# Spin attention block followed by a two-choice routed expert layer

A Trainium2 kernel in raw Bass, and a series of changes to it. Each change is traced through the code, then its result is given.

The kernel normalises two batches of tokens, forms spin vectors, runs softmax attention over them with a global row, and sends tokens to two experts each through DRAM slots. Four score banks of 512 columns cover N = 2048 tokens, so TB = 16, CB = 4, NCH = 8 and NP = 8. The PE writes eight PSUM banks: `S` (four), `T` (two, used alternately for transposes), `O` and `M`; for spin products, energies and what passes through `T`, ACT takes a high part and DVE subtracts it to get the low part. Each engine runs its own program, and counted semaphores such as `t_fill`, `t_hi`, `t_lo` and `m_fill`, `m_hi`, `m_lo` hand each bank from writer to readers and back. Attention works in pairs of query tiles, with `values` accumulating in `O`, `out_T` copying it out and `turn_back` transposing it back.

## The inputs

The reference program's inputs, by name, type and shape:

~~~text
L0_attn_x: float32 [2, 2048, 128]
L0_attn_W_spin: float32 [128, 128]
L0_attn_b_spin: float32 [128]
L0_attn_W_global: float32 [128, 128]
L0_attn_W_J: float32 [128, 128]
L0_attn_beta: float32 [1]
L0_ffn_Wg: float32 [16, 128]
L0_ffn_bg: float32 [16]
L0_ffn_Wgu: float32 [16, 128, 256]
L0_ffn_bgu: float32 [16, 256]
L0_ffn_Wd: float32 [16, 128, 128]
L0_ffn_bd: float32 [16, 128]
~~~

## The kernel

This version passes the check below. Parts that the changes do not touch are left out, as marked.

~~~python
from contextlib import ExitStack
import concourse.bass as bass
from concourse import mybir
F32 = mybir.dt.float32
F32R = mybir.dt.float32r
BF16 = mybir.dt.bfloat16
U32 = mybir.dt.uint32
I32 = mybir.dt.int32
ALU = mybir.AluOpType
ACT = mybir.ActivationFunctionType
AX = mybir.AxisListType
P = 128
EPS = 1e-5
LIMIT = 7.0
ALPHA = 1.702
def build(nc, x, W_spin, b_spin, W_global, W_J, beta, Wg, bg, Wgu, bgu, Wd, bd, out):
    NB, N, D = x.shape
    NE, _, F2 = Wgu.shape
    F = F2 // 2
    assert D == P and F == P and N % 512 == 0
    TB = N // P
    NT = NB * TB
    CB = TB // 4
    NCH = NT // 4
    NP = TB // 2
    NSLOT_TILES = 2 * NT + NE
    NG = NSLOT_TILES // 4
    WC = F2 + D
    SCALE = 1.0 / float(D) ** 0.5
    BIG = 3.0e38
    ROUTED_BY = 3
    SCATTER_STEP = 6
    assert NSLOT_TILES % 8 == 0 and NB == 2 and NE * NT == 512
    x_v = x.rearrange("b (p t) d -> b p t d", p=P)
    out_v = out.rearrange("b (p t) d -> b p t d", p=P)
    slots_x = nc.dram_tensor("slots_x", [NSLOT_TILES * P, D], F32, kind="Internal").ap()
    slots_y = nc.dram_tensor("slots_y", [NSLOT_TILES * P, D], F32, kind="Internal").ap()
    part = nc.dram_tensor("part", [P, TB, D], F32, kind="Internal").ap()
    bias_parts = nc.dram_tensor("bias_parts", [2, NE, WC], F32, kind="Internal").ap()
    slots_x_v = slots_x.rearrange("(s p) d -> p s d", p=P)
    slots_y_v = slots_y.rearrange("(s p) d -> p s d", p=P)
    with ExitStack() as ctx:
        def sb(name, shape, dt=F32):
            return ctx.enter_context(nc.sbuf_tensor(name, shape, dt))
        def ps(name, shape):
            return ctx.enter_context(nc.psum_tensor(name, shape, F32))
        def sem(name):
            return ctx.enter_context(nc.semaphore(name))
# ... lines 49 to 80 left out
        shift = sb("shift", [P, NT])
        epsc = sb("epsc", [P, 1])
        msum = sb("msum", [P, CB + 1])
        mx4 = sb("mx4", [P, 2, 4])
        nmax = sb("nmax", [P, 2])
        dn = sb("dn", [P, NT, 4])
        den = sb("den", [P, 2])
        rden = sb("rden", [P, 2])
        iot = sb("iot", [P, NSLOT_TILES], I32)
        w12 = sb("w12", [P, 2, NT])
        posu = sb("posu", [P, 2, NT], U32)
        ends = sb("ends", [P, NE])
        count_of = sb("count_of", [1, NSLOT_TILES])
        eid = sb("eid", [1, NSLOT_TILES], I32)
        pTh_flat, pTl_flat = (w[:].rearrange("p a b -> p (a b)") for w in (pTh, pTl))
        def part_slot(k):
            return tuple(w[:, 512 * k:512 * k + 512].rearrange("p (a b) -> p a b", a=4) for w in (pTh_flat, pTl_flat))
        xT = [part_slot(k) for k in range(4)]
        gT = [part_slot(2), part_slot(3)]
        b_hl = tuple(w[0:NE, 2048:2048 + WC] for w in (pTh_flat, pTl_flat))
        xb_last = gu_sb[:, 0, 0].rearrange("p (a d) -> p a d", a=4)[:, 0:2]
        rb_last = gu_sb[:, 0, 0].rearrange("p (a d) -> p a d", a=4)[:, 2:4]
        mk = rb[:].rearrange("p a b -> p (a b)").rearrange("p (k t) -> p k t", t=NT)
        bufs = [gu_sb[:, a, c] for a in range(2) for c in range(2)]
        bufs += [xy[:, a].rearrange("p b d -> p (b d)") for a in range(4)]
        LOGIT, KEY, OH1, OH2, TOT, INC = (w.rearrange("p (t e) -> p t e", t=NT) for w in bufs[0:6])
        MASK = bufs[6].rearrange("p (e t) -> p e t", e=NE)
        small = bufs[7][:, 0:6 * NE].rearrange("p (k e) -> p k e", e=NE)
        rev, j128 = bufs[7][:, 6 * NE:7 * NE], bufs[7][:, 7 * NE:7 * NE + NT]
        w4_st = gu_sb[:, 0].rearrange("p a n -> p (a n)")[:, 0:4 * P].rearrange("p (a n) -> p a n", a=4)
        b_st = gu_sb[0:NE, 1].rearrange("p a n -> p (a n)")[:, 0:WC]
        b_ad = th[0:NE, 0:WC]
        S = ps("S", [P, 4, 512])
        T = ps("T", [P, 2, 512])
        O = ps("O", [P, 512])
        M = ps("M", [P, 512])
        def spin_bank(c):
            return (M[:], S[:, 0], S[:, 1], M[:])[c]
        ld_x = [sem(f"ld_x{c}") for c in range(NCH)]
        ld_w, ld_b = sem("ld_w"), sem("ld_b")
        ld_gu, ld_d = sem("ld_gu"), sem("ld_d")
        consts = sem("consts")
        route_consts = sem("route_consts")
        zeroed = sem("zeroed")
        dchain = sem("dchain")
        rstd_in, rstd_mid = sem("rstd_in"), sem("rstd_mid")
        rstd_ready = sem("rstd_ready")
        xn_ready = [sem("xn_ready0"), sem("xn_ready1")]
        wt_turned, wt_hi, wt_done = sem("wt_turned"), sem("wt_hi"), sem("wt_done")
        t_fill, t_hi, t_lo = sem("t_fill"), sem("t_hi"), sem("t_lo")
        m_fill, m_hi, m_lo = sem("m_fill"), sem("m_hi"), sem("m_lo")
        xT_used = sem("xT_used")
        log_done = sem("log_done")
        mean_ready, g_done, g_ready = sem("mean_ready"), sem("g_done"), sem("g_ready")
        dlt, exp_dlt = sem("dlt"), sem("exp_dlt")
        eid_ready = sem("eid_ready")
        log_out = sem("log_out")
        oh_ready, rank_fill, rank_out, routed = sem("oh_ready"), sem("rank_fill"), sem("rank_out"), sem("routed")
        w_hi, w_lo = sem("w_hi"), sem("w_lo")
        b_adj, b_hi, b_lo = sem("b_adj"), sem("b_hi"), sem("b_lo")
        wb_clear, b_out, b_in = sem("wb_clear"), sem("b_out"), sem("b_in")
        score_done = sem("score_done")
        max4 = sem("max4")
        max_ready = sem("max_ready")
        exp_done = sem("exp_done")
        e_fill, e_hi, e_lo = sem("e_fill"), sem("e_hi"), sem("e_lo")
        pv_done, oT_ready, back_done = sem("pv_done"), sem("oT_ready"), sem("back_done")
        den_ready, pre_ready, tanh_ready = sem("den_ready"), sem("pre_ready"), sem("tanh_ready")
        sg_half, sg_ready = sem("sg_half"), sem("sg_ready")
        xb_in, xb_out, base_ready, fin_ready = sem("xb_in"), sem("xb_out"), sem("base_ready"), sem("fin_ready")
        rb_in, rb_out, rb_ready = sem("rb_in"), sem("rb_out"), sem("rb_ready")
        gat_last = sem("gat_last")
        last_in = sem("last_in")
        scat = sem("scat")
        gat_a, gat_b = sem("gat_a"), sem("gat_b")
        ffn_half = sem("ffn_half")
        xg_in = [sem("xg_in0"), sem("xg_in1")]
        y_out = [sem("y_out0"), sem("y_out1")]
        gu_done, gate_ready, up_ready, au_ready = sem("gu_done"), sem("gate_ready"), sem("up_ready"), sem("au_ready")
        th_ready, ga_ready, y_done, y_ready = sem("th_ready"), sem("ga_ready"), sem("y_done"), sem("y_ready")
        T_PRO = [0, 0]
        n = NCH + CB
        T_ATT = [n, 0]
        n += 4 * TB
        T_PRO[1] = n
        n += 2 * CB
        T_MOE = n
        n += 2 * NG
        T_ATT[1] = n
        M_PRO = [0, CB]
        def rows_fill(g):
            return T_MOE + (g if isinstance(g, int) and g < 2 else 2 * g - 2)
        def gated_fill(g):
            if isinstance(g, int) and g >= NG - 2:
                return T_MOE + g + NG
            return T_MOE + 2 * g + 3
        def bc(ap, shape, at):
            return ap.unsqueeze(at).broadcast_to(shape)
        block = ctx.enter_context(nc.Block())
        @block.sync
        def _(sp):
            with nc.allow_non_contiguous_dma(reason="small vectors"):
                def load_x(c):
                    b, t = c // CB, 4 * (c % CB)
                    sp.dma_start(xn[:, 4 * c:4 * c + 4], x_v[b][:, t:t + 4]).then_inc(ld_x[c], 16)
                load_x(0)
                load_x(1)
                sp.dma_start(w4_st[:, 0], W_spin).then_inc(ld_w, 16)
                sp.dma_start(w4_st[:, 1], W_J).then_inc(ld_w, 16)
                sp.dma_start(w4_st[:, 2], W_global).then_inc(ld_w, 16)
                sp.dma_start(w4_st[0:NE, 3], Wg).then_inc(ld_w, 16)
                sp.dma_start(bspin[:], b_spin.unsqueeze(1)).then_inc(ld_w, 16)
                sp.dma_start(betac[:], beta.partition_broadcast(P)).then_inc(ld_w, 16)
                sp.dma_start(bgr[:], bg.partition_broadcast(P)).then_inc(ld_w, 16)
                load_x(2)
                load_x(3)
                sp.dma_start(b_st[:, 0:F2], bgu).then_inc(ld_b, 16)
                sp.dma_start(b_st[:, F2:WC], bd).then_inc(ld_b, 16)
                for c in range(CB, NCH):
                    load_x(c)
                sp.dma_start(wl[:, :, F2:WC].bitcast(F32), Wd.rearrange("e k n -> k e n")).then_inc(ld_d, 16)
# ... lines 202 to 234 left out
                for k in range(NP):
# ... lines 236 to 242 left out
                    sp.wait_ge(rb_ready, k + 1)
                    sp.dma_start(out_v[0][:, 2 * k:2 * k + 2], rb_last if last else rb[:]).then_inc(rb_out, 16)
                    sp.wait_ge(fin_ready, k + 1 + NP)
                    sp.dma_start(out_v[1][:, 2 * k:2 * k + 2], xb_last if last else xb[:]).then_inc(xb_out, 16)
                sp.wait_ge(xb_out, 2 * NP * 16)
                sp.wait_ge(rb_out, NP * 16)
        @block.gpsimd
        def _(pool):
# ... lines 251 to 270 left out
            def cut_weights(k):
                part = slice(k * NE // 4, (k + 1) * NE // 4)
                nc.gpsimd.tensor_copy(wh[:, part], wl[:, part].bitcast(F32)).then_inc(w_hi, 1)
                pool.wait_ge(w_hi, k + 1)
                nc.gpsimd.tensor_tensor(wl[:, part], wl[:, part].bitcast(F32), wh[:, part].bitcast(F32),
                                        ALU.subtract).then_inc(w_lo, 1)
            def fin(g):
                pool.wait_ge(tanh_ready, g + 1)
                if g < NP:
                    pool.wait_ge(xb_in, 16 * (g + 1))
                else:
                    pool.wait_ge(base_ready, g + 1 - NP)
                total = xb_last if g == 2 * NP - 1 else xb[:]
                nc.gpsimd.tensor_tensor(total, total, sg[:], ALU.add).then_inc(fin_ready, 1)
            def sg_step(g):
# ... lines 286 to 288 left out
                if k == 0:
                    pool.wait_ge(t_lo, T_PRO[g // NP] + (NCH + CB if g == 0 else 2 * CB))
                    pool.wait_ge(g_ready, g // NP + 1)
                nc.gpsimd.tensor_tensor(sg[:], sh[:, 2 * k:2 * k + 2].bitcast(F32), sl[:, 2 * k:2 * k + 2].bitcast(F32),
                                        ALU.add).then_inc(sg_half, 1)
                pool.wait_ge(sg_half, g + 1)
                nc.gpsimd.tensor_tensor(sg[:], sg[:], bc(gb[:], [P, 2, D], 1), ALU.add).then_inc(sg_ready, 1)
            def scatter(first, last):
                for t in range(first, last):
                    for c in range(2):
                        pool.indirect_dma_start(slots_x, bass.IndirectOffsetOnAxis(ap=posu[:, c, t:t + 1], axis=0),
                                                xn[:, t], None).then_inc(scat, 16)
# ... lines 301 to 320 left out
            def gather(side, t, c, done):
                pool.indirect_dma_start(xy[:, side, 2 * (t % 2) + c], None, slots_y,
                                        bass.IndirectOffsetOnAxis(ap=posu[:, c, t:t + 1], axis=0)).then_inc(done, 16)
            for k in range(NP):
                if k:
                    fin(NP + k - 1)
                sg_step(NP + k)
                if k < NP - 1:
                    for side, (done, t0) in enumerate(((gat_a, 2 * k), (gat_b, TB + 2 * k))):
                        if k:
                            pool.wait_ge(rb_ready if side == 0 else base_ready, k)
                        for t in range(2):
                            for c in range(2):
                                gather(side, t0 + t, c, done)
                if NP - 5 <= k < NP - 1:
                    t = k - (NP - 5)
                    for c in range(2):
                        gather(2 + t // 2, (t // 2) * TB + TB - 2 + t % 2, c, gat_last)
            fin(2 * NP - 1)
        @block.tensor
        def _(pe):
            def three(o, ah, al, bh, bl, start=True, stop=True):
                nc.tensor.matmul(o, ah, bh, start=start, stop=False)
                nc.tensor.matmul(o, ah, bl, start=False, stop=False)
                return nc.tensor.matmul(o, al, bh, start=False, stop=stop)
            def t_free(n):
                if not isinstance(n, int) or n >= 2:
                    pe.wait_ge(t_lo, n - 1)
            def turn(n, tile, parity, ready=None):
                t_free(n)
                for a in range(4):
                    m = nc.tensor.transpose(T[:, parity, a * P:(a + 1) * P], tile(a), ident[:])
                m.then_inc(t_fill, 1)
            def keep_warm(n):
                for _ in range(n):
                    nc.tensor.matmul(O[:, 0:P], onesb[:], tri[:], start=True, stop=True)
            pe.wait_ge(consts, 9)
            keep_warm(40)
            pe.wait_ge(ld_w, 112)
            for a in range(3):
                nc.tensor.transpose(S[:, 0, a * P:(a + 1) * P], w4_st[:, a], ident[:])
            nc.tensor.transpose(S[:, 0, 3 * P:3 * P + NE], w4_st[0:NE, 3], ident[0:NE, 0:NE]).then_inc(wt_turned, 1)
            def spin(c, m):
                xh, xl = xT[c % 4]
                if c == 3:
                    pe.wait_ge(m_lo, m + 1)
                three(spin_bank(c), wspTh[:], wspTl[:], flat(xh), flat(xl)).then_inc(m_fill, 1)
            def flat(ap):
                return ap.rearrange("p a b -> p (a b)")
            def turn_tokens(b, c, n):
                pe.wait_ge(xn_ready[b], c + 1)
                turn(n, lambda a: xn[:, b * TB + 4 * c + a], n % 2)
            def energy(i):
                lo, hi = sTl[:, bass.ds(i * 2 * P, 2 * P)], sTh[:, bass.ds(i * 2 * P, 2 * P)]
                three(M[:, 0:2 * P], wjTh[:], wjTl[:], hi, lo).then_inc(e_fill, 1)
            turn_tokens(0, 0, 0)
            keep_warm(0)
            turn_tokens(0, 1, 1)
            keep_warm(0)
            pe.wait_ge(wt_done, 1)
            for c in range(NCH):
                keep_warm(0)
                pe.wait_ge(t_lo, c + 1)
                if c < CB:
                    spin(c, 0)
                if c + 2 < NCH:
                    turn_tokens((c + 2) // CB, (c + 2) % CB, c + 2)
                if c == CB:
                    pe.wait_ge(m_lo, CB)
                    energy(0)
                xh, xl = xT[c % 4]
                for a in range(4):
                    o = S[:, 2:4].rearrange("p b n -> p (b n)")[:, (4 * c + a) * 2 * NE:(4 * c + a + 1) * 2 * NE]
                    nc.tensor.matmul(o, xh[:, a], wgT2[:], start=True, stop=False)
                    m = nc.tensor.matmul(o[:, 0:NE], xl[:, a], wgT2[:, 0:NE], start=False, stop=True)
                m.then_inc(log_done, 1)
            def s_rows(b, n0):
                for c in range(CB):
                    n = n0 + c
                    t_free(n)
                    pe.wait_ge(m_lo, M_PRO[b] + c + 1)
                    for a in range(4):
                        o = T[:, n % 2, a * P:(a + 1) * P]
                        nc.tensor.matmul(o, sTh[:, (4 * c + a) * P:(4 * c + a + 1) * P], identr[:], start=True, stop=False)
                        m = nc.tensor.matmul(o, sTl[:, (4 * c + a) * P:(4 * c + a + 1) * P], identr[:], start=False, stop=True)
                    m.then_inc(t_fill, 1)
            def global_row(b):
                pe.wait_ge(mean_ready, b + 1)
                nc.tensor.matmul(O[:, 0:D], mean_bc, wglT[:], start=True, stop=True).then_inc(g_done, 1)
            mean_bc = oT[:, 0:P]
            ohb = th[:].bitcast(BF16)[:, 0:NT * NE]
            def count_pairs(k):
                if k == 0:
                    pe.wait_ge(oh_ready, 1)
                nc.tensor.matmul(M[:], (onesb, tri)[k][:], ohb, start=True, stop=True).then_inc(rank_fill, 1)
            def score(q, half, j):
                if not (isinstance(q, int) and q == 0):
                    pe.wait_ge(exp_done, 4 * q - 4 + j + 1)
                e_h, e_l = eTh[:, half * P:(half + 1) * P], eTl[:, half * P:(half + 1) * P]
                three(S[:, j], e_h, e_l, sTh[:, 512 * j:512 * j + 512],
                      sTl[:, 512 * j:512 * j + 512]).then_inc(score_done, 1)
            def turn_prob(q, half, n, j):
                t_free(n + j)
                pe.wait_ge(exp_done, 4 * q + j + 1)
                for a in range(4):
                    m = nc.tensor.transpose(T[:, j % 2, a * P:(a + 1) * P],
                                            prob[:, half, (4 * j + a) * P:(4 * j + a + 1) * P], ident[:])
                m.then_inc(t_fill, 1)
            def stage(q, half, n, first=0):
                for j in range(first, 4):
                    turn_prob(q, half, n, j)
                    score(q + 1, 1 - half, j)
            def values(n, first, last):
                for t in range(first, last):
                    if t % 4 == 0:
                        pe.wait_ge(t_lo, n + 4 + t // 4 + 1)
                    m = three(O[:, 0:2 * P], sh[:, t], sl[:, t], pTh[:, t], pTl[:, t], start=t == 0, stop=t == TB - 1)
                if last == TB:
                    m.then_inc(pv_done, 1)
            def turn_back(g):
                pe.wait_ge(oT_ready, g + 1)
                nc.tensor.transpose(O[:, 2 * P:3 * P], oT[:, 0:P], ident[:])
                nc.tensor.transpose(O[:, 3 * P:4 * P], oT[:, P:2 * P], ident[:]).then_inc(back_done, 1)
            def attention(b):
                q0, g0, n0 = b * TB, b * NP, T_ATT[b]
                if b == 0:
                    pe.wait_ge(e_lo, 1)
                    score(q0, 0, 0)
                    score(q0, 0, 1)
                    pe.wait_ge(log_out, 2)
                    score(q0, 0, 2)
                    score(q0, 0, 3)
                    s_rows(0, NCH)
                    global_row(0)
                stage(q0, 0, n0)
                energy(1)
                turn_prob(q0 + 1, 1, n0 + 4, 0)
                pe.wait_ge(e_lo, g0 + 2)
                score(q0 + 2, 0, 0)
                pe.wait_ge(g_ready, b + 1)
                def pair(i, last=False):
                    stage(q0 + 2 * i + 1, 1, n0 + 8 * i + 4, first=1)
                    if b == 0 and isinstance(i, int) and i == 2:
                        count_pairs(1)
                    values(n0 + 8 * i, 0, 8)
                    if b == 0 and isinstance(i, int) and i == 1:
                        count_pairs(0)
                    values(n0 + 8 * i, 8, TB - 4)
                    stage(q0 + 2 * i + 2, 0, n0 + 8 * i + 8)
                    if b == 0 and isinstance(i, int) and i in (1, 2):
                        pe.wait_ge(rank_out, i)
                    if not last:
                        energy(i + 2)
                    values(n0 + 8 * i, TB - 4, TB)
                    turn_prob(q0 + 2 * i + 3, 1, n0 + 8 * i + 12, 0)
                    if not last:
                        pe.wait_ge(e_lo, g0 + i + 3)
                        score(q0 + 2 * i + 4, 0, 0)
                    turn_back(g0 + i)
                straight = 3 if b == 0 else 0
                for i in range(straight):
                    pair(i)
                with pe.Fori(straight, NP - 2) as i:
                    pair(i)
                pair(NP - 2, last=True)
                i = NP - 1
                for j in range(1, 4):
                    turn_prob(q0 + 2 * i + 1, 1, n0 + 8 * i + 4, j)
                values(n0 + 8 * i, 0, TB)
                turn_back(g0 + i)
            attention(0)
            pe.wait_ge(exp_done, 4 * TB)
            pe.wait_ge(pre_ready, NP)
            turn_tokens(1, 0, T_PRO[1])
            turn_tokens(1, 1, T_PRO[1] + 1)
            for c in range(CB):
                pe.wait_ge(t_lo, T_PRO[1] + c + 1)
                spin(c, M_PRO[1])
                if c + 2 < CB:
                    turn_tokens(1, c + 2, T_PRO[1] + c + 2)
            pe.wait_ge(m_lo, 2 * CB)
            energy(0)
            s_rows(1, T_PRO[1] + CB)
            global_row(1)
            wh2, wl2, wb2 = (w[:].rearrange("p e n -> p (e n)") for w in (wh, wl, wb))
            def experts_of(g):
                _, columns = nc.values_load_multi_w_load_instructions(
                    eid[0:1, bass.ds(4 * g, 4)], engines=(mybir.EngineType.PE,), min_val=0, max_val=(NE - 1) * WC,
                    skip_runtime_bounds_check_because="the chip's own list of experts")
                return columns
            def turn_slots(g, u, bank, count):
                pe.wait_ge(xg_in[u], count)
                for a in range(4):
                    m = nc.tensor.transpose(T[:, bank, a * P:(a + 1) * P], xy[:, u, a], ident[:])
                m.then_inc(t_fill, 1)
            def gate_up(g, u):
                xh, xl = xT[u]
                for a, e in enumerate(experts_of(g)):
                    o = S[:, 2 * u + a // 2, (a % 2) * F2:(a % 2 + 1) * F2]
                    cols = bass.ds(e, F2)
                    nc.tensor.matmul(o, onesr[:], wb2[:, cols], start=True, stop=False)
                    m = three(o, xh[:, a], xl[:, a], wh2[:, cols], wl2[:, cols], start=False)
                m.then_inc(gu_done, 1)
            def turn_gated(g, u, bank):
                pe.wait_ge(ga_ready, g + 1)
                for a in range(4):
                    m = nc.tensor.transpose(T[:, bank, a * P:(a + 1) * P], gu_sb[:, u, 1, a * P:(a + 1) * P], ident[:])
                m.then_inc(t_fill, 1)
            def down(g, u):
                gh, gl = gT[u]
                for a, e in enumerate(experts_of(g)):
                    cols = bass.ds(e + F2, D)
                    o = (O, M)[u][:, a * P:(a + 1) * P]
                    nc.tensor.matmul(o, onesr[:], wb2[:, cols], start=True, stop=False)
                    m = three(o, gh[:, a], gl[:, a], wh2[:, cols], wl2[:, cols], start=False)
                m.then_inc(y_done, 1)
            def expert_step(g, u, count, rows=True, results=True):
# ... lines 538 to 540 left out
                gate_up(g, u)
                turn_gated(g - 1, 1 - u, 1 if rows else 0)
                if results:
                    down(g - 2, u)
            pe.wait_ge(w_lo, 4)
            pe.wait_ge(b_in, 16)
            pe.wait_ge(eid_ready, 1)
            pe.wait_ge(g_ready, 2)
            pe.wait_ge(t_lo, T_MOE)
            turn_slots(0, 0, 0, 16)
# ... lines 551 to 575 left out
        def _(act):
            def hi(n, parity, dst, src=None):
                act.wait_ge(t_fill, n + 1)
                nc.scalar.activation(dst, T[:, parity].rearrange("p (a b) -> p a b", a=4), ACT.Copy).then_inc(t_hi, 1)
            act.wait_ge(consts, 9)
            nc.scalar.activation(identr[:], ident[:], ACT.Copy).then_inc(wt_hi, 1)
            def deviation(c):
                act.wait_ge(rstd_in, c + 1)
                nc.scalar.activation(rstd[:, 4 * c:4 * c + 4], mv[:, 4 * c:4 * c + 4, 1], ACT.Sqrt,
                                     bias=epsc[:]).then_inc(rstd_mid, 1)
            def normalise(c):
                act.wait_ge(rstd_ready, c + 1)
                for t in range(4 * c, 4 * c + 4):
                    ins = nc.scalar.activation(xn[:, t], xn[:, t], ACT.Identity, bias=shift[:, t:t + 1],
                                               scale=rstd[:, t:t + 1])
                ins.then_inc(xn_ready[0], 1)
# ... lines 592 to 601 left out
            def spin_hi(b, c):
                act.wait_ge(m_fill, M_PRO[b] + c + 1)
                nc.scalar.activation(sTh[:, 512 * c:512 * c + 512], spin_bank(c), ACT.Identity, bias=bspin[:],
                                     accum_out=msum[:, c:c + 1]).then_inc(m_hi, 1)
            def tokens_hi(c, n):
                if 4 <= n < NCH:
                    act.wait_ge(log_done, n - 3)
                hi(n, n % 2, xT[c % 4][0])
            def rows_of_s(b, n0):
                for c in range(CB):
                    hi(n0 + c, c % 2, sh[:, 4 * c:4 * c + 4])
            def energy_hi(g):
                act.wait_ge(e_fill, g + 1)
                nc.scalar.activation(eTh[:], M[:, 0:2 * P], ACT.Copy, scale=SCALE).then_inc(e_hi, 1)
# ... lines 616 to 619 left out
            normalise(3)
            for c in range(NCH):
                if c < CB:
                    spin_hi(0, c)
                if c + 2 < NCH:
                    tokens_hi(c + 2, c + 2)
                if c < CB:
# ... lines 627 to 632 left out
            def expo(q, half, j):
                nc.scalar.activation(prob[:, half, 512 * j:512 * j + 512], S[:, j], ACT.Exp, bias=nmax[:, half:half + 1],
                                     accum_out=dn2[:, bass.ds(4 * q + j, 1)]).then_inc(exp_done, 1)
            def prob_hi(n, half, j):
                hi(n + j, j % 2, pTh[:, 4 * j:4 * j + 4, half * P:(half + 1) * P])
            def stage(q, half, n):
                for j in range(3):
                    expo(q, half, j + 1)
                    prob_hi(n, half, j)
                prob_hi(n, half, 3)
            dn2 = dn[:].rearrange("p t j -> p (t j)")
            def tanh_step(g):
                act.wait_ge(pre_ready, g + 1)
                nc.scalar.activation(sg[:], sg[:], ACT.Tanh, scale=betac[:]).then_inc(tanh_ready, 1)
            def attention(b):
                q0, g0, n0 = b * TB, b * NP, T_ATT[b]
                if b == 0:
                    act.wait_ge(log_done, NCH)
                    act.wait_ge(b_out, 32)
                if b == 0:
                    rows_of_s(0, NCH)
                    global_copy(0)
                act.wait_ge(max_ready, q0 + 1)
                expo(q0, 0, 0)
                stage(q0, 0, n0)
                energy_hi(g0 + 1)
                act.wait_ge(max_ready, q0 + 2)
                expo(q0 + 1, 1, 0)
                def pair(i, first=False, last=False):
                    stage(q0 + 2 * i + 1, 1, n0 + 8 * i + 4)
                    if not first:
                        tanh_step(g0 + i - 1)
                    act.wait_ge(max_ready, q0 + 2 * i + 3)
                    for j in range(4):
                        expo(q0 + 2 * i + 2, 0, j)
                    if b == 0 and isinstance(i, int) and i == 1:
                        act.wait_ge(dlt, 1)
                        nc.scalar.activation(mk[:, 5], mk[:, 4], ACT.Exp).then_inc(exp_dlt, 1)
                    for j in range(3):
                        prob_hi(n0 + 8 * i + 8, 0, j)
                    if not last:
                        energy_hi(g0 + i + 2)
                    act.wait_ge(max_ready, q0 + 2 * i + 4)
                    expo(q0 + 2 * i + 3, 1, 0)
                    act.wait_ge(pv_done, g0 + i + 1)
                    prob_hi(n0 + 8 * i + 8, 0, 3)
                straight = 2 if b == 0 else 1
                for i in range(straight):
                    pair(i, first=i == 0)
                with act.Fori(straight, NP - 2) as i:
                    pair(i)
                pair(NP - 2, last=True)
                i = NP - 1
                stage(q0 + 2 * i + 1, 1, n0 + 8 * i + 4)
                tanh_step(g0 + i - 1)
                tanh_step(g0 + i)
            def global_copy(b):
                act.wait_ge(g_done, b + 1)
                nc.scalar.activation(gb[:], O[:, 0:D], ACT.Copy).then_inc(g_ready, 1)
            attention(0)
            tokens_hi(0, T_PRO[1])
# ... lines 694 to 702 left out
            def rows_hi(n, bank, g, u):
                if not (isinstance(g, int) and g < 2):
                    act.wait_ge(gu_done, g - 1)
                hi(n, bank, xT[u][0])
            def gated_hi(n, bank, g, u):
                if not (isinstance(g, int) and g < 2):
                    act.wait_ge(y_done, g - 1)
                hi(n, bank, gT[u][0])
            def sigmoid_half(g, u):
                act.wait_ge(gate_ready, g + 1)
                if not (isinstance(g, int) and g == 0):
                    act.wait_ge(ga_ready, g)
                nc.scalar.activation(th[:], gu_sb[:, u, 0], ACT.Tanh, scale=ALPHA).then_inc(th_ready, 1)
            def y_copy(g, u, stored):
                act.wait_ge(y_done, g + 1)
                if not (isinstance(stored, int) and stored == 0):
                    act.wait_ge(y_out[u], stored)
                nc.scalar.activation(xy[:, 2 + u], (O, M)[u][:].rearrange("p (a d) -> p a d", a=4),
                                     ACT.Copy).then_inc(y_ready, 1)
# ... lines 722 to 724 left out
            def expert_step(g, u, stored, rows=True, results=True):
                if rows:
                    rows_hi(T_MOE + 2 * g, 0, g + 1, 1 - u)
                gated_hi(T_MOE + 2 * g + (1 if rows else 0), 1 if rows else 0, g - 1, 1 - u)
                sigmoid_half(g, u)
                if results:
# ... lines 731 to 744 left out
        def _(dve):
            v = nc.vector
            count = [0]
            def link(ins):
                count[0] += 1
                ins.then_inc(dchain, 1)
                dve.wait_ge(dchain, count[0])
            def lo(n, parity, dst, high):
                dve.wait_ge(t_hi, n + 1)
                v.tensor_tensor(dst, T[:, parity].rearrange("p (a b) -> p a b", a=4), high.bitcast(F32),
                                ALU.subtract).then_inc(t_lo, 1)
            def spin_lo(b, c):
                dve.wait_ge(m_hi, M_PRO[b] + c + 1)
                v.scalar_tensor_tensor(out=sTl[:, 512 * c:512 * c + 512], in0=spin_bank(c), scalar=bspin[:],
                                       in1=sTh[:, 512 * c:512 * c + 512].bitcast(F32), op0=ALU.add,
                                       op1=ALU.subtract).then_inc(m_lo, 1)
            def mean_step(b):
                dve.wait_ge(m_hi, M_PRO[b] + CB)
                link(v.tensor_reduce(msum[:, CB:CB + 1], msum[:, 0:CB], AX.X, ALU.add))
                link(v.tensor_scalar(msum[:, CB:CB + 1], msum[:, CB:CB + 1], 1.0 / N, None, ALU.mult))
                v.tensor_scalar(oT[:, 0:P], ident[:], 0.0, msum[:, CB:CB + 1], ALU.mult, ALU.add).then_inc(mean_ready, 1)
# ... lines 766 to 773 left out
            def inverse(c):
                dve.wait_ge(rstd_mid, c + 1)
                r = rstd[:, 4 * c:4 * c + 4]
                link(v.reciprocal(r, r))
                v.scalar_tensor_tensor(out=shift[:, 4 * c:4 * c + 4], in0=mv[:, 4 * c:4 * c + 4, 0], scalar=-1.0, in1=r,
                                       op0=ALU.mult, op1=ALU.mult).then_inc(rstd_ready, 1)
# ... lines 780 to 797 left out
            def tokens_lo(c, n):
                lo(n, n % 2, xT[c % 4][1], xT[c % 4][0])
            def rows_of_s(b, n0):
                for c in range(CB):
                    lo(n0 + c, c % 2, sl[:, 4 * c:4 * c + 4], sh[:, 4 * c:4 * c + 4])
            def energy_lo(g):
                dve.wait_ge(e_hi, g + 1)
                v.scalar_tensor_tensor(out=eTl[:], in0=M[:, 0:2 * P], scalar=SCALE, in1=eTh[:].bitcast(F32),
                                       op0=ALU.mult, op1=ALU.subtract).then_inc(e_lo, 1)
            def of_batch(w, b):
                return w[:, b * TB:(b + 1) * TB]
            def copy_logits(b):
                dve.wait_ge(log_done, (b + 1) * CB)
                dve.wait_ge(ld_w, 112)
                parts = S[:, 2 + b].rearrange("p (t k e) -> p t k e", k=2, e=NE)
                L = of_batch(LOGIT, b)
                link(v.tensor_tensor(L, parts[:, :, 0], bc(bgr[:], [P, TB, NE], 1), ALU.add))
                v.tensor_tensor(L, L, parts[:, :, 1], ALU.add).then_inc(log_out, 1)
            def best(L, K, top, place):
                sh3 = list(L.shape)
                link(v.tensor_reduce(top, L, AX.X, ALU.max))
                link(v.tensor_tensor(K, L, bc(top, sh3, 2), ALU.is_equal))
                link(v.tensor_tensor(K, K, bc(rev, sh3, 1), ALU.mult))
                link(v.tensor_reduce(place, K, AX.X, ALU.max))
            def first_choice(b):
                dve.wait_ge(log_out, b + 1)
                dve.wait_ge(route_consts, 4)
                place = of_batch(mk[:, 1], b)
                best(of_batch(LOGIT, b), of_batch(KEY, b), of_batch(mk[:, 0], b), place)
                link(v.tensor_tensor(of_batch(OH1, b), of_batch(KEY, b), bc(place, [P, TB, NE], 2), ALU.is_equal))
            def second_choice():
                link(v.scalar_tensor_tensor(out=LOGIT, in0=OH1, scalar=-BIG, in1=LOGIT, op0=ALU.mult, op1=ALU.add))
                best(LOGIT, KEY, mk[:, 2], mk[:, 3])
            tokens_lo(0, 0)
            inverse(3)
            tokens_lo(1, 1)
            for c in range(NCH):
                if c < CB:
                    spin_lo(0, c)
                if c + 2 < NCH:
                    tokens_lo(c + 2, c + 2)
                if c < CB:
# ... lines 840 to 867 left out
            TOT_F, INC_F = bufs[4], bufs[5]
            TOT_E, INC_E, KEY_E = (w.rearrange(by_expert, e=NE) for w in (bufs[4], bufs[5], bufs[1]))
# ... lines 870 to 899 left out
            def shares():
                dve.wait_ge(exp_dlt, 1)
                link(v.tensor_scalar(mk[:, 7], mk[:, 5], 1.0, None, ALU.add))
                link(v.reciprocal(w12[:, 0], mk[:, 7]))
                link(v.tensor_tensor(w12[:, 1], w12[:, 0], mk[:, 5], ALU.mult))
                list_experts()
            def bank_max(q, half, j):
                dve.wait_ge(score_done, 4 * q + j + 1)
                return v.tensor_reduce(mx4[:, half, j:j + 1], S[:, j], AX.X, ALU.max)
            def tile_max(q, half):
                dve.wait_ge(max4, q + 1)
                v.tensor_reduce(nmax[:, half:half + 1], mx4[:, half], AX.X, ALU.max, negate=True).then_inc(max_ready, 1)
            def prob_lo(n, half, j):
                cols = slice(half * P, (half + 1) * P)
                lo(n + j, j % 2, pTl[:, 4 * j:4 * j + 4, cols], pTh[:, 4 * j:4 * j + 4, cols])
            def stage(q, half, n):
                for j in range(2):
                    prob_lo(n, half, j)
                    bank_max(q + 1, 1 - half, j)
                bank_max(q + 1, 1 - half, 2)
                bank_max(q + 1, 1 - half, 3).then_inc(max4, 1)
                tile_max(q + 1, 1 - half)
                prob_lo(n, half, 2)
            def out_T(g):
                dve.wait_ge(pv_done, g + 1)
                v.tensor_copy(oT[:], O[:, 0:2 * P]).then_inc(oT_ready, 1)
# ... lines 926 to 947 left out
            def base(b, i):
                if b == 0:
                    return
                last = isinstance(i, int) and i == NP - 1
                if last:
                    dve.wait_ge(last_in, 32)
                else:
                    dve.wait_ge(rb_in, 16 * (i + 1))
                if last:
                    dve.wait_ge(gat_last, 128)
                else:
                    dve.wait_ge(gat_a, 64 * (i + 1))
                add_experts(rb_last if last else rb, 2 if last else 0, 2 * i, i, 0, rb_ready)
                if not last:
                    dve.wait_ge(xb_in, 16 * (i + 1) + 16 * NP)
                    dve.wait_ge(gat_b, 64 * (i + 1))
                add_experts(xb_last if last else xb, 3 if last else 1, 2 * i + TB, i, 1, base_ready)
            def attention(b):
                q0, g0, n0 = b * TB, b * NP, T_ATT[b]
                if b == 0:
                    for j in range(4):
# ... lines 969 to 971 left out
                if b == 0:
                    rows_of_s(0, NCH)
                    first_choice(1)
                stage(q0, 0, n0)
                energy_lo(g0 + 1)
                prob_lo(n0, 0, 3)
                def pair(i, first=False, last=False, route=None):
                    stage(q0 + 2 * i + 1, 1, n0 + 8 * i + 4)
                    prob_lo(n0 + 8 * i + 4, 1, 3)
                    if not first:
                        base(b, i - 1)
                    if route:
                        route()
                    stage(q0 + 2 * i + 2, 0, n0 + 8 * i + 8)
                    if not last:
                        energy_lo(g0 + i + 2)
                    out_T(g0 + i)
                    prob_lo(n0 + 8 * i + 8, 0, 3)
                    combine(g0 + i, q0 + 2 * i)
                routes = (second_choice, choices, expert_starts, slots, shares) if b == 0 else (None,)
                for i, route in enumerate(routes):
                    pair(i, first=i == 0, route=route)
# ... lines 994 to 1001 left out
                base(b, i)
                out_T(g0 + i)
                combine(g0 + i, q0 + 2 * i)
            copy_logits(1)
            attention(0)
# ... lines 1007 to 1016 left out
            def gate_up(g, u):
                dve.wait_ge(gu_done, g + 1)
                t3 = S[:, 2 * u:2 * u + 2].rearrange("p b (a f s) -> p (b a) f s", a=2, s=2)
                gate, up = (gu_sb[:, u, s].rearrange("p (a f) -> p a f", a=4) for s in range(2))
                v.tensor_scalar(gate, t3[:, :, :, 0], LIMIT, 0.5, ALU.min, ALU.mult).then_inc(gate_ready, 1)
                v.tensor_scalar(up, t3[:, :, :, 1], 1.0 - LIMIT, 1.0 + LIMIT, ALU.max, ALU.min).then_inc(up_ready, 1)
            def gated(g, u):
                dve.wait_ge(th_ready, g + 1)
                dve.wait_ge(au_ready, g + 1)
                v.scalar_tensor_tensor(out=gu_sb[:, u, 1], in0=th[:], scalar=1.0, in1=gu_sb[:, u, 1],
                                       op0=ALU.add, op1=ALU.mult).then_inc(ga_ready, 1)
            def rows_lo(n, bank, u):
                lo(n, bank, xT[u][1], xT[u][0])
            def gated_lo(n, bank, u):
                lo(n, bank, gT[u][1], gT[u][0])
            def expert_step(g, u, rows=True):
                if rows:
                    rows_lo(T_MOE + 2 * g, 0, 1 - u)
                gated(g - 1, 1 - u)
                gate_up(g, u)
                gated_lo(T_MOE + 2 * g + (1 if rows else 0), 1 if rows else 0, 1 - u)
            rows_lo(T_MOE, 0, 0)
            rows_lo(T_MOE + 1, 1, 1)
# ... lines 1040 to 1054 left out
_INS = ["L0_attn_x", "L0_attn_W_spin", "L0_attn_b_spin", "L0_attn_W_global", "L0_attn_W_J", "L0_attn_beta",
        "L0_ffn_Wg", "L0_ffn_bg", "L0_ffn_Wgu", "L0_ffn_bgu", "L0_ffn_Wd", "L0_ffn_bd"]
def kernel(**inputs):
# ... lines 1058 to 1063 left out
    for name in _INS:
        a = _np.ascontiguousarray(inputs[name])
        arrays[f"in_{name}"] = a
        args.append(nc.dram_tensor(f"in_{name}", a.shape, _mybir.dt.from_np(a.dtype), kind="ExternalInput").ap())
    shape = inputs["L0_attn_x"].shape
    args.append(nc.dram_tensor("out_y", shape, _mybir.dt.float32, kind="ExternalOutput").ap())
    build(nc, *args)
    r = _run(nc, [arrays], core_ids=[0])
    return r.results[0]["out_y"]
~~~

## The check

Each version is built for the chip and then run in the instruction-level simulator with its race detector on. The run must end, and the outputs must be finite and agree with the reference within bounds. A version can fail by a data race (a PSUM bank conflict among them), a semaphore race, a deadlock, NaN or inf, wrong values, a read of memory that it has not written, or a refusal by the build. The simulator fills memory that was never written with NaN and refuses most reads of bytes that still belong to an earlier tile.

## Change 1, to the kernel above

~~~diff
--- before.py
+++ after.py
@@ -115,7 +115,7 @@
         O = ps("O", [P, 512])
         M = ps("M", [P, 512])
         def spin_bank(c):
-            return (M[:], S[:, 0], S[:, 1], M[:])[c]
+            return (M[:], S[:, 0], S[:, 1], O[:])[c]
         ld_x = [sem(f"ld_x{c}") for c in range(NCH)]
         ld_w, ld_b = sem("ld_w"), sem("ld_b")
         ld_gu, ld_d = sem("ld_gu"), sem("ld_d")
@@ -360,10 +360,8 @@
             for a in range(3):
                 nc.tensor.transpose(S[:, 0, a * P:(a + 1) * P], w4_st[:, a], ident[:])
             nc.tensor.transpose(S[:, 0, 3 * P:3 * P + NE], w4_st[0:NE, 3], ident[0:NE, 0:NE]).then_inc(wt_turned, 1)
-            def spin(c, m):
+            def spin(c):
                 xh, xl = xT[c % 4]
-                if c == 3:
-                    pe.wait_ge(m_lo, m + 1)
                 three(spin_bank(c), wspTh[:], wspTl[:], flat(xh), flat(xl)).then_inc(m_fill, 1)
             def flat(ap):
                 return ap.rearrange("p a b -> p (a b)")
@@ -374,15 +372,15 @@
                 lo, hi = sTl[:, bass.ds(i * 2 * P, 2 * P)], sTh[:, bass.ds(i * 2 * P, 2 * P)]
                 three(M[:, 0:2 * P], wjTh[:], wjTl[:], hi, lo).then_inc(e_fill, 1)
             turn_tokens(0, 0, 0)
-            keep_warm(0)
+            keep_warm(10)
             turn_tokens(0, 1, 1)
-            keep_warm(0)
+            keep_warm(10)
             pe.wait_ge(wt_done, 1)
             for c in range(NCH):
-                keep_warm(0)
+                keep_warm(6)
                 pe.wait_ge(t_lo, c + 1)
                 if c < CB:
-                    spin(c, 0)
+                    spin(c)
                 if c + 2 < NCH:
                     turn_tokens((c + 2) // CB, (c + 2) % CB, c + 2)
                 if c == CB:
@@ -495,7 +493,7 @@
             turn_tokens(1, 1, T_PRO[1] + 1)
             for c in range(CB):
                 pe.wait_ge(t_lo, T_PRO[1] + c + 1)
-                spin(c, M_PRO[1])
+                spin(c)
                 if c + 2 < CB:
                     turn_tokens(1, c + 2, T_PRO[1] + c + 2)
             pe.wait_ge(m_lo, 2 * CB)
~~~

The change moves the fourth spin product from `M` to `O`, drops the `m_lo` wait inside `spin`, and gives the three zero-length `keep_warm` calls lengths of 10, 10 and 6. Two things are to be checked: whether every `keep_warm` write to `O` is ordered after `spin_lo(0, 3)` has read that bank, and whether batch 1's `spin(3)` writes `O` only after attention's last readers of it finish.

At `c = 3` of the prologue loop `spin(3)` fills `O` and raises `m_fill` to 4. `spin_hi(0, 3)` on ACT then reads `O` and raises `m_hi`, and `spin_lo(0, 3)` on DVE reads it and raises `m_lo`. Meanwhile the PE goes on to `turn_tokens(1, 1, 5)`, which waits for `xn_ready[1]` at 2 and for `t_lo` at 4. The fourth `t_lo` increment is `tokens_lo(3, 3)`, issued by DVE at `c = 1`. Neither wait counts `m_hi` or `m_lo`.

Iteration 4 opens with `keep_warm(6)`, six writes of `O[:, 0:P]`. `pe.wait_ge(m_lo, CB)` stands later in that iteration. ACT can therefore be reading `O` when the PE writes it, and the PSUM page of the Trainium skill states that two engines on one bank and quadrant collide without arbitration.

Batch 1's `spin(3)` stands behind the `oT_ready` wait of pair 7 and `pe.wait_ge(pre_ready, NP)`, so that place is not the break. The race is on `O` in batch 0.

Verdict: it fails with a data race.

Result: the version failed with a data race.

~~~text
PsumBankConflict: PSUM bank conflict (core 0): PE WRITE(O) and the earlier Activation READ(O) both use PSUM bank 6, partitions 0-31, and nothing orders them: the earlier instruction is Activation instruction #38 and engine PE is only synchronized with Activation instructions through #36. Two engines may not access one 2048-byte PSUM bank within the same 32-partition quadrant at the same time, reads included and whether or not their bytes overlap (here partitions 0-127 on Activation and 0-127 on PE): the bank is one single-ported RAM per partition and the hardware does not arbitrate. On trn2 the NEFF runs to completion and NRT reports TRAINIUM_NC_ERROR_TYPE_PSUM_COLLISION (NRT_EXEC_COMPLETED_WITH_ERR, code 1004), a colliding read can return corrupted data and a colliding Activation or DVE write is mostly dropped; measured for every pairing of a PE write, an Activation read or write and a DVE read or write in one block, clean across quadrants and across banks. Order the two with a semaphore wait, or put them on different banks. (neuron-cc's scheduler fences such pairs, in a pass concourse does not run; Tile serializes the accesses to each PSUM bank.)
[cut]
~~~

## Change 2, to the kernel above

This one passes the check and is taken as given; some later changes start from it.

~~~diff
--- before.py
+++ after.py
@@ -360,10 +360,8 @@
             for a in range(3):
                 nc.tensor.transpose(S[:, 0, a * P:(a + 1) * P], w4_st[:, a], ident[:])
             nc.tensor.transpose(S[:, 0, 3 * P:3 * P + NE], w4_st[0:NE, 3], ident[0:NE, 0:NE]).then_inc(wt_turned, 1)
-            def spin(c, m):
+            def spin(c):
                 xh, xl = xT[c % 4]
-                if c == 3:
-                    pe.wait_ge(m_lo, m + 1)
                 three(spin_bank(c), wspTh[:], wspTl[:], flat(xh), flat(xl)).then_inc(m_fill, 1)
             def flat(ap):
                 return ap.rearrange("p a b -> p (a b)")
@@ -374,15 +372,15 @@
                 lo, hi = sTl[:, bass.ds(i * 2 * P, 2 * P)], sTh[:, bass.ds(i * 2 * P, 2 * P)]
                 three(M[:, 0:2 * P], wjTh[:], wjTl[:], hi, lo).then_inc(e_fill, 1)
             turn_tokens(0, 0, 0)
-            keep_warm(0)
+            keep_warm(16)
             turn_tokens(0, 1, 1)
-            keep_warm(0)
+            keep_warm(16)
             pe.wait_ge(wt_done, 1)
             for c in range(NCH):
-                keep_warm(0)
+                keep_warm(12)
                 pe.wait_ge(t_lo, c + 1)
                 if c < CB:
-                    spin(c, 0)
+                    spin(c)
                 if c + 2 < NCH:
                     turn_tokens((c + 2) // CB, (c + 2) % CB, c + 2)
                 if c == CB:
@@ -495,7 +493,7 @@
             turn_tokens(1, 1, T_PRO[1] + 1)
             for c in range(CB):
                 pe.wait_ge(t_lo, T_PRO[1] + c + 1)
-                spin(c, M_PRO[1])
+                spin(c)
                 if c + 2 < CB:
                     turn_tokens(1, c + 2, T_PRO[1] + c + 2)
             pe.wait_ge(m_lo, 2 * CB)
~~~

## Change 3, on top of change 2

~~~diff
--- before.py
+++ after.py
@@ -115,7 +115,7 @@
         O = ps("O", [P, 512])
         M = ps("M", [P, 512])
         def spin_bank(c):
-            return (M[:], S[:, 0], S[:, 1], M[:])[c]
+            return (M[:], S[:, 0], S[:, 1], O[:])[c]
         ld_x = [sem(f"ld_x{c}") for c in range(NCH)]
         ld_w, ld_b = sem("ld_w"), sem("ld_b")
         ld_gu, ld_d = sem("ld_gu"), sem("ld_d")
@@ -372,12 +372,12 @@
                 lo, hi = sTl[:, bass.ds(i * 2 * P, 2 * P)], sTh[:, bass.ds(i * 2 * P, 2 * P)]
                 three(M[:, 0:2 * P], wjTh[:], wjTl[:], hi, lo).then_inc(e_fill, 1)
             turn_tokens(0, 0, 0)
-            keep_warm(16)
+            keep_warm(0)
             turn_tokens(0, 1, 1)
-            keep_warm(16)
+            keep_warm(0)
             pe.wait_ge(wt_done, 1)
             for c in range(NCH):
-                keep_warm(12)
+                keep_warm(0)
                 pe.wait_ge(t_lo, c + 1)
                 if c < CB:
                     spin(c)
@@ -460,6 +460,8 @@
                     stage(q0 + 2 * i + 1, 1, n0 + 8 * i + 4, first=1)
                     if b == 0 and isinstance(i, int) and i == 2:
                         count_pairs(1)
+                    if isinstance(i, int) and i == 0:
+                        pe.wait_ge(g_ready, b + 1)
                     values(n0 + 8 * i, 0, 8)
                     if b == 0 and isinstance(i, int) and i == 1:
                         count_pairs(0)
@@ -471,11 +473,11 @@
                         energy(i + 2)
                     values(n0 + 8 * i, TB - 4, TB)
                     turn_prob(q0 + 2 * i + 3, 1, n0 + 8 * i + 12, 0)
+                    turn_back(g0 + i)
                     if not last:
                         pe.wait_ge(e_lo, g0 + i + 3)
                         score(q0 + 2 * i + 4, 0, 0)
-                    turn_back(g0 + i)
-                straight = 3 if b == 0 else 0
+                straight = 3 if b == 0 else 1
                 for i in range(straight):
                     pair(i)
                 with pe.Fori(straight, NP - 2) as i:
~~~

The change puts spin chunk 3 in `O`, empties the `keep_warm` calls of 16, 16 and 12, adds a `g_ready` wait in pair 0, moves `turn_back` before the next `score`, and unrolls batch 1's first pair. Two things are to be checked: whether `turn_back` can wait on `oT_ready` there without a cycle of waits, and whether chunk 3's readers finish with `O` before its next writer.

`turn_back(g0 + i)` waits for `oT_ready` at `g0 + i + 1`, raised by DVE's `out_T(g0 + i)` after `pv_done`. The PE raises `pv_done` in `values(n0 + 8 * i, TB - 4, TB)`, two calls earlier. Ahead of `out_T` in DVE's `pair`, the second `stage` takes scores of tile `q0 + 2 * i + 3`, and `energy_lo(g0 + i + 2)` takes the product of `energy(i + 2)`; the PE has issued both by then. Scores of tile `q0 + 2 * i + 4` are first read in DVE's next pair, so nothing before `out_T` needs the `score` that now follows. The added `g_ready` wait repeats one already passed, and batch 1's six trips become 1 + 5.

`m_lo` reaches 4 only when `spin_lo(0, 3)` has read `O`, and that waits for `m_hi` at 4, raised by `spin_hi(0, 3)`. `keep_warm(0)` issues nothing, so the next writer of `O` is `global_row(0)`, after `pe.wait_ge(m_lo, CB)`. In batch 1, `spin(3)` comes after `turn_back(7)` and `pe.wait_ge(pre_ready, NP)`, and `pe.wait_ge(m_lo, 2 * CB)` stands ahead of `global_row(1)` likewise.

Verdict: it passes the check.

Result: the version passed the check.

## Change 4, on top of change 3

~~~diff
--- before.py
+++ after.py
@@ -460,8 +460,6 @@
                     stage(q0 + 2 * i + 1, 1, n0 + 8 * i + 4, first=1)
                     if b == 0 and isinstance(i, int) and i == 2:
                         count_pairs(1)
-                    if isinstance(i, int) and i == 0:
-                        pe.wait_ge(g_ready, b + 1)
                     values(n0 + 8 * i, 0, 8)
                     if b == 0 and isinstance(i, int) and i == 1:
                         count_pairs(0)
@@ -473,11 +471,11 @@
                         energy(i + 2)
                     values(n0 + 8 * i, TB - 4, TB)
                     turn_prob(q0 + 2 * i + 3, 1, n0 + 8 * i + 12, 0)
-                    turn_back(g0 + i)
                     if not last:
                         pe.wait_ge(e_lo, g0 + i + 3)
                         score(q0 + 2 * i + 4, 0, 0)
-                straight = 3 if b == 0 else 1
+                    turn_back(g0 + i)
+                straight = 3 if b == 0 else 0
                 for i in range(straight):
                     pair(i)
                 with pe.Fori(straight, NP - 2) as i:
~~~

The change removes the `g_ready` wait inside `pair`, returns `turn_back` to after the next `score`, and sets `straight` back to 0 for batch 1. Two things are to be checked: whether the `g_ready` wait ahead of the pairs orders `global_copy`'s read of `O` before the first `values`, and whether the `e_lo` and `exp_done` waits now ahead of `turn_back` can be met without it.

`global_row(b)` writes `O[:, 0:D]` and raises `g_done`; `global_copy(b)` on ACT waits for that, reads the same columns and raises `g_ready` to `b + 1`. In the PE's `attention(b)` the line `pe.wait_ge(g_ready, b + 1)` stands after `score(q0 + 2, 0, 0)` and ahead of every `pair`. The first `values` lies inside `pair(0)`, so ACT's read is complete before it writes `O`. The removed wait asked for the same count again.

`e_lo` at `g0 + i + 3` comes from `energy_lo(g0 + i + 2)`, which DVE issues ahead of `out_T(g0 + i)`. It needs `energy_hi(g0 + i + 2)`, fed by the `energy(i + 2)` that the PE issued earlier in the pair. The `score` asks for `exp_done` at `4 * (q0 + 2 * i + 3) + 1`, the count `turn_prob` has just asked for. ACT issues that `expo` ahead of its `pv_done` wait. Neither chain uses this pair's `back_done`, so `turn_back` can follow. Batch 1's loop makes six trips from 0, and its guards in `pair` need `b == 0`.

Verdict: it passes the check.

Result: the version passed the check.

## Change 5, on top of change 2

~~~diff
--- before.py
+++ after.py
@@ -115,7 +115,7 @@
         O = ps("O", [P, 512])
         M = ps("M", [P, 512])
         def spin_bank(c):
-            return (M[:], S[:, 0], S[:, 1], M[:])[c]
+            return (M[:], S[:, 0], S[:, 1], O[:])[c]
         ld_x = [sem(f"ld_x{c}") for c in range(NCH)]
         ld_w, ld_b = sem("ld_w"), sem("ld_b")
         ld_gu, ld_d = sem("ld_gu"), sem("ld_d")
~~~

The change gives the fourth spin product the bank `O` instead of `M`, leaving the `keep_warm` calls of 16, 16 and 12 as they are. Two things are to be checked: whether batch 1's `spin(3)` writes `O` only after attention's last reads of it, and whether `spin_hi(0, 3)` and `spin_lo(0, 3)` finish reading `O` before a later `keep_warm(12)` writes it.

`attention(0)` ends on the PE with `turn_back(7)`, which waits for `oT_ready` at 8, the increment of `out_T(7)` after it copies `O[:, 0:2 * P]`. Then come `pe.wait_ge(exp_done, 4 * TB)` and `pe.wait_ge(pre_ready, NP)`, the count on which `tanh_step(7)` takes pair 7's sums from `sg`. Batch 1's `spin(3)` stands behind all of these.

In batch 0, `spin(3)` raises `m_fill` to 4, and that is the only wait in `spin_hi(0, 3)`. The PE does not stop for the read: `turn_tokens(1, 1, 5)` asks for `xn_ready[1]` at 2 and `t_lo` at 4, and the fourth `t_lo` increment is `tokens_lo(3, 3)` from `c = 1`. The logit matmuls follow, then iteration 4's `keep_warm(12)` writes `O[:, 0:P]` twelve times, ahead of `pe.wait_ge(m_lo, CB)`.

Those writes lie beyond what `m_fill` at 4 covers, so they can land before or during ACT's read of `O`. They overwrite 128 columns of chunk 3, and overlapping accesses collide by the PSUM page of the Trainium skill.

Verdict: it fails with a data race.

Result: the version failed with a data race.

~~~text
PsumBankConflict: PSUM bank conflict (core 0): Activation READ(O) and the earlier PE WRITE(O) both use PSUM bank 6, partitions 0-31, and nothing orders them: the earlier instruction is PE instruction #199 and engine Activation is only synchronized with PE instructions through #180. Two engines may not access one 2048-byte PSUM bank within the same 32-partition quadrant at the same time, reads included and whether or not their bytes overlap (here partitions 0-127 on PE and 0-127 on Activation): the bank is one single-ported RAM per partition and the hardware does not arbitrate. On trn2 the NEFF runs to completion and NRT reports TRAINIUM_NC_ERROR_TYPE_PSUM_COLLISION (NRT_EXEC_COMPLETED_WITH_ERR, code 1004), a colliding read can return corrupted data and a colliding Activation or DVE write is mostly dropped; measured for every pairing of a PE write, an Activation read or write and a DVE read or write in one block, clean across quadrants and across banks. Order the two with a semaphore wait, or put them on different banks. (neuron-cc's scheduler fences such pairs, in a pass concourse does not run; Tile serializes the accesses to each PSUM bank.)
[cut]
~~~

## Change 6, on top of change 3

~~~diff
--- before.py
+++ after.py
@@ -116,6 +116,8 @@
         M = ps("M", [P, 512])
         def spin_bank(c):
             return (M[:], S[:, 0], S[:, 1], O[:])[c]
+        def row_bank(b, c):
+            return ((O[:], M[:], O[:], O[:]), (S[:, 0], S[:, 1], O[:], M[:]))[b][c]
         ld_x = [sem(f"ld_x{c}") for c in range(NCH)]
         ld_w, ld_b = sem("ld_w"), sem("ld_b")
         ld_gu, ld_d = sem("ld_gu"), sem("ld_d")
@@ -143,6 +145,7 @@
         max4 = sem("max4")
         max_ready = sem("max_ready")
         exp_done = sem("exp_done")
+        r_fill, r_hi, r_lo = sem("r_fill"), sem("r_hi"), sem("r_lo")
         e_fill, e_hi, e_lo = sem("e_fill"), sem("e_hi"), sem("e_lo")
         pv_done, oT_ready, back_done = sem("pv_done"), sem("oT_ready"), sem("back_done")
         den_ready, pre_ready, tanh_ready = sem("den_ready"), sem("pre_ready"), sem("tanh_ready")
@@ -159,7 +162,7 @@
         gu_done, gate_ready, up_ready, au_ready = sem("gu_done"), sem("gate_ready"), sem("up_ready"), sem("au_ready")
         th_ready, ga_ready, y_done, y_ready = sem("th_ready"), sem("ga_ready"), sem("y_done"), sem("y_ready")
         T_PRO = [0, 0]
-        n = NCH + CB
+        n = NCH
         T_ATT = [n, 0]
         n += 4 * TB
         T_PRO[1] = n
@@ -460,8 +463,6 @@
                     stage(q0 + 2 * i + 1, 1, n0 + 8 * i + 4, first=1)
                     if b == 0 and isinstance(i, int) and i == 2:
                         count_pairs(1)
-                    if isinstance(i, int) and i == 0:
-                        pe.wait_ge(g_ready, b + 1)
                     values(n0 + 8 * i, 0, 8)
                     if b == 0 and isinstance(i, int) and i == 1:
                         count_pairs(0)
@@ -473,11 +474,11 @@
                         energy(i + 2)
                     values(n0 + 8 * i, TB - 4, TB)
                     turn_prob(q0 + 2 * i + 3, 1, n0 + 8 * i + 12, 0)
-                    turn_back(g0 + i)
                     if not last:
                         pe.wait_ge(e_lo, g0 + i + 3)
                         score(q0 + 2 * i + 4, 0, 0)
-                straight = 3 if b == 0 else 1
+                    turn_back(g0 + i)
+                straight = 3 if b == 0 else 0
                 for i in range(straight):
                     pair(i)
                 with pe.Fori(straight, NP - 2) as i:
~~~

The change defines `row_bank` and three `r_` semaphores, starts the `T_ATT` numbering at `NCH` instead of `NCH + CB`, and restores the earlier `turn_back`, `g_ready` and `straight` code. Two things are to be checked: whether `T_ATT[0]` equals the number of `T` fills counted on `t_fill`, `t_hi` and `t_lo` before attention's stages, and whether `global_copy` reads `O` before the first `values` writes it.

Before attention's first `stage`, the prologue makes eight `T` fills, numbered 0 to 7, and `s_rows(0, NCH)` makes four more, 8 to 11. That is 12, while `T_ATT[0]` is now 8, so `stage(q0, 0, n0)` reuses numbers 8 to 11.

On ACT, `prob_hi(8, 0, 0)` waits for `t_fill` at 9. ACT has already passed `t_fill` at 12 in its own `rows_of_s`, so the wait holds nothing back and does not show that `turn_prob` has filled the bank. It reads `T[:, 0]`. DVE's `rows_of_s` reads that same bank at `c = 2` through `lo(10, 0, ...)`, the eleventh `t_lo` increment. ACT knows only that ten are done: fill 11 passed `t_free(11)`, which asks for `t_lo` at 10. Both engines can thus read `T[:, 0]` together, and the PSUM page of the Trainium skill counts reads against reads as collisions.

For `O`, `pe.wait_ge(g_ready, b + 1)` ahead of the pairs still follows `global_copy`'s read, so that place holds. `row_bank` and the `r_` semaphores have no user in the diff.

Verdict: it fails with a data race.

Result: the version failed with a data race.

~~~text
PsumBankConflict: PSUM bank conflict (core 0): Activation READ(T) and the earlier DVE READ(T) both use PSUM bank 4, partitions 0-31, and nothing orders them: the earlier instruction is DVE instruction #132 and engine Activation is only synchronized with DVE instructions through #131. Two engines may not access one 2048-byte PSUM bank within the same 32-partition quadrant at the same time, reads included and whether or not their bytes overlap (here partitions 0-127 on DVE and 0-127 on Activation): the bank is one single-ported RAM per partition and the hardware does not arbitrate. On trn2 the NEFF runs to completion and NRT reports TRAINIUM_NC_ERROR_TYPE_PSUM_COLLISION (NRT_EXEC_COMPLETED_WITH_ERR, code 1004), a colliding read can return corrupted data and a colliding Activation or DVE write is mostly dropped; measured for every pairing of a PE write, an Activation read or write and a DVE read or write in one block, clean across quadrants and across banks. Order the two with a semaphore wait, or put them on different banks. (neuron-cc's scheduler fences such pairs, in a pass concourse does not run; Tile serializes the accesses to each PSUM bank.)
[cut]
~~~
